# A change to a kernel

A Trainium2 kernel in raw Bass. Each change is traced through the code before it is run; then its result is given, and at the end why.

## The inputs

From the reference program:

~~~python
kernel_name = 'mk_prb_d1_jaxref_r4_eb16c9'
_drawn_inputs = setup_inputs
def setup_inputs(seed: int=0):
    np.random.seed(seed)
    _w = jnp.asarray
    def _L0_attn_setup():
        import jax, jax.numpy as jnp
        import numpy as np
        D_MODEL = 256
        STATE_DIM = 64
        BATCH = 4
        SEQ_LEN = 1024
        key = jax.random.key(seed)
        k_u, k_B, k_C = jax.random.split(key, 3)
        u = jax.random.normal(k_u, (BATCH, SEQ_LEN, D_MODEL), dtype=jnp.float32)
        log_lambda = jnp.linspace(2.94, 4.6, STATE_DIM, dtype=jnp.float32)
        B_w = jax.random.normal(k_B, (STATE_DIM, D_MODEL), dtype=jnp.float32) / np.sqrt(D_MODEL)
        C_w = jax.random.normal(k_C, (D_MODEL, STATE_DIM), dtype=jnp.float32) / np.sqrt(STATE_DIM)
        D = jnp.ones((D_MODEL,), dtype=jnp.float32)
        return {'u': u, 'log_lambda': log_lambda, 'B_w': B_w, 'C_w': C_w, 'D': D}
    _L0_attn_in = _L0_attn_setup()
    def _L0_ffn_setup():
        import jax, jax.numpy as jnp
        import numpy as np
        B, S, D, E, F = (4, 512, 256, 8, 1024)
        MIN_CAPACITY = 4
        def _make_waff():
            g = D // E
            scale = E / D
            w = np.zeros((E, D), np.float32)
            for i in range(E):
                w[i, i * g:(i + 1) * g] = scale
            return jnp.asarray(w)
        key = jax.random.key(seed)
        ks = jax.random.split(key, 6)
        inputs = jax.random.normal(ks[0], (B, S, D), dtype=jnp.float32)
        W1 = jax.random.normal(ks[1], (E, D, F), dtype=jnp.float32) * (1.0 / np.sqrt(D))
        b1 = jnp.zeros((E, F), dtype=jnp.float32)
        W2 = jax.random.normal(ks[2], (E, F, D), dtype=jnp.float32) * (1.0 / np.sqrt(F))
        b2 = jnp.zeros((E, D), dtype=jnp.float32)
        return {'inputs': inputs, 'waff': _make_waff(), 'W1': W1, 'b1': b1, 'W2': W2, 'b2': b2, 'affinity_threshold': jnp.float32(0.5)}
    _L0_ffn_in = _L0_ffn_setup()
    _d = {'L0_attn_u': _L0_attn_in['u'], 'L0_attn_log_lambda': _L0_attn_in['log_lambda'], 'L0_attn_B_w': _L0_attn_in['B_w'], 'L0_attn_C_w': _L0_attn_in['C_w'], 'L0_attn_D': _L0_attn_in['D'], 'L0_ffn_waff': _L0_ffn_in['waff'], 'L0_ffn_W1': _L0_ffn_in['W1'], 'L0_ffn_b1': _L0_ffn_in['b1'], 'L0_ffn_W2': _L0_ffn_in['W2'], 'L0_ffn_b2': _L0_ffn_in['b2'], 'L0_ffn_affinity_threshold': _L0_ffn_in['affinity_threshold']}
    _x0 = _d['L0_attn_u']
    _d['L0_attn_u'] = jax.random.normal(jax.random.fold_in(jax.random.key(seed), 1), (16, 512, 256), dtype=_x0.dtype)
    del _x0
    return _d
def setup_inputs(seed=0):
    import zlib
    import numpy as np
    out = dict(_drawn_inputs(seed))
    spreads = {'L0_attn_D': (1.0, 0.2), 'L0_ffn_b1': (0.0, 0.302), 'L0_ffn_b2': (0.0, 0.1)}
    factors = {}
    for name, (base, spread) in spreads.items():
        noise = np.random.default_rng([zlib.crc32(name.encode()), seed]).standard_normal(out[name].shape)
        drawn = base * np.exp(spread * noise) if base else spread * noise
        out[name] = jnp.asarray(drawn.astype(out[name].dtype))
    for name, factor in factors.items():
        out[name] = (out[name] * factor).astype(out[name].dtype)
    return out
~~~

## The kernel

This version passes the check below. Parts that the changes do not touch are left out, as marked.

~~~python
import concourse.bass as bass
from concourse import mybir
from contextlib import ExitStack
F32 = mybir.dt.float32
F16 = mybir.dt.float16
I32 = mybir.dt.int32
ACT = mybir.ActivationFunctionType
ALU = mybir.AluOpType
AX = mybir.AxisListType
P = 128
def moe_ssm_kernel(nc, u, log_lambda, B_w, C_w, D_w, waff, W1, b1, W2, b2, threshold, out, xn_dram, base_dram, num_dram):
    B, S, D = u.shape
    N = B_w.shape[0]
    E, _, F = W1.shape
    Q = S // P
    T = B * Q
    TE = T * E
    TOKENS = B * S
    K = D // P
    C = F // P
    W = 2 * P
    NT = TOKENS // W + E - 1
    NS = 2 * NT
    PAIRS = B // 2
    UW = K * F
    NE = N + E
    QD = Q * D
    assert N == 64 and B * E == P and K * F == C * D and PAIRS == E and NT % 2 == 1
    EPS = 1e-5
    XS = 2.0 ** 11
    NEAR = -(2.0 ** -25)
    UNITS = 2 * E
    LATE = 4
    EARLY = UNITS - LATE
    PEEL = 10
    u_v = u.rearrange("b (p q) d -> p b (q d)", q=Q)
    xn_v = xn_dram.rearrange("(b p q) d -> p b (q d)", p=P, q=Q)
    base_v = base_dram.rearrange("(b p q) d -> p b (q d)", p=P, q=Q)
    out_rows = out.rearrange("b s d -> (b s) d")
    w1_v = W1.rearrange("e (k p) f -> e p k f", p=P)
    w2_v = W2.rearrange("e (c p) d -> e p c d", p=P)
    bmax_rows = num_dram.rearrange("(r m) c -> r (m c)", m=2)[8:9, :]
    with ExitStack() as ctx:
        def sb(name, cols, dt=F32, rows=P):
            return ctx.enter_context(nc.sbuf_tensor(name, [rows, cols], dt))
        def sem(name):
            return ctx.enter_context(nc.semaphore(name))
        def part(t, off, n):
            return t[:, off:off + n]
        area = sb("area", 4 * E * UW // 2)
        ring = sb("ring", 4 * UW)
        work = sb("work", 10 * QD)
        ident = sb("ident", P)
        ones = sb("ones", P)
# ... lines 55 to 61 left out
        c_bc = sb("c_bc", D)
        b1t = sb("b1t", E * C)
        gelu_b = sb("gelu_b", E * C)
        lam = sb("lam", 4)
        lam_c = lam[:, 3:4]
        small = sb("small", 96)
        bmax = sb("bmax", 2 * E)
        rstd = sb("rstd", T)
        exps = sb("exps", UNITS, I32)
        exp_h = sb("exp_h", E, I32)
        tmp_i = sb("tmp_i", 2 * E, I32)
        wnorm = sb("wnorm", E)
        thr_bc = sb("thr_bc", 1)
        wsum = sb("wsum", UNITS + 2)
        wmax = sb("wmax", UNITS)
        scale_w = sb("scale_w", UNITS)
        inv_in = sb("inv_in", E)
        h_scale = sb("h_scale", E)
        inv_out = sb("inv_out", E)
        tri16 = sb("tri16", P, F16)
        ones16 = sb("ones16", P, F16)
        rc16 = sb("rc16", E, F16)
        w9 = sb("w9", E + 1)
        end9 = sb("end9", E + 1)
        tile_expert = sb("tile_expert", NT, I32)
        idx_x = sb("idx_x", 8, I32)
        idx_b = sb("idx_b", 8, I32)
        bits = sb("bits", 8, I32)
        search, cnt = small[:, 64:72], small[:, 72:80]
        area16 = area[:, :].bitcast(F16)
        HALF16 = 2 * E * UW
        def high(e, w, off, n):
            return area16[:, w * HALF16 + e * 2 * UW + off:w * HALF16 + e * 2 * UW + off + n]
        def low(e, w, off, n):
            return area16[:, w * HALF16 + e * 2 * UW + UW + off:w * HALF16 + e * 2 * UW + UW + off + n]
        def xn_(b):
            return part(area, b // 2 * 4 * QD + b % 2 * QD, QD)
        def xu_(b):
            return part(area, b // 2 * 4 * QD + 2 * QD + b % 2 * QD, QD)
        def xn_cols(i):
            return part(area, i * 4 * QD, 2 * QD)
        def xu_cols(i):
            return part(area, i * 4 * QD + 2 * QD, 2 * QD)
        TG = T // 4
        PLANE = TG * NS // 2
# ... lines 107 to 124 left out
        def twice(x):
            return x.bitcast(F16).rearrange("p (t two) -> p t two", two=2)
# ... lines 127 to 143 left out
        def late_at(n):
            return part(area, (UNITS - 1) * UW, UW) if n % 2 == 0 else raw_late
        def raw_at(n):
            return {14: g_bc, 15: part(area, (UNITS - 1) * UW, UW)}.get(n, raw[n % 4])
# ... lines 148 to 155 left out
        HW = C * W
        h32 = part(ring, 0, HW)
        hpar = [part(ring, HW, HW), part(ring, 2 * HW, HW)]
        hhi = [x[:, 0:HW // 2].bitcast(F16) for x in hpar]
# ... lines 160 to 166 left out
        def psum(name, cols):
            return ctx.enter_context(nc.psum_tensor(name, [P, cols], F32))
# ... lines 169 to 172 left out
        ps_num = psum("ps_num", TE)
        ps_g = psum("ps_g", TE)
        ps_bu = [ps_bu0, ps_bu1]
        AFF_AT = TE - 1
        ps_h = [ps_t[:, 0:512], ps_t[:, 512:1024], ps_y[:, 0:512], ps_y[:, 512:1024]]
        CQ = C // 4
        QW = CQ * W
        ps_x = [ps_num, ps_g]
        ps_o = ps_bu
        s = {n: sem(n) for n in (
            "p_early", "p_late", "consts", "pe_const", "dve_const", "act_const", "lam_exp",
            "x_in0", "x_in1", "x_in2", "x_in3", "x_in4", "x_in5", "x_in6", "x_in7", "x_in8",
            "w_in0", "w_in1", "w_in2", "w_in3", "w_late0", "w_late1",
            "ve_ok", "std", "rstd_ok", "xn_ok", "xt_ok", "xt_out", "bu_ok", "scan_ok", "num_ok", "y_ok", "dx_ok", "base_ok",
            "xn_out0", "xn_out1", "xn_out2", "xn_out3", "xn_out4", "xn_out5", "xn_out6", "xn_out7",
            "base_out0", "base_out1", "base_out2", "base_out3", "base_out4", "base_out5", "base_out6", "base_out7",
            "wsum_ok", "bound_ok", "wscale_ok", "whi_ok", "wlo_ok", "g_pe", "g_out", "c_ok", "b1_ok",
            "low_ok", "dve_chain", "r_pool", "bmax_ok", "bmax_out", "bmax_in", "bmax_used", "scales_ok",
            "xnorm_ok", "xroot_ok", "gelu_ok", "aff_ok", "affsum_ok", "rows_t", "aff_t", "rows_ok", "oh_ok", "counts_ok", "exp_ok", "counts_used", "tiles_ok", "sig_ok", "cap_ok",
            "search", "key_hi_ok", "hi_found", "key_lo_ok", "lo_found", "places_ok", "plane_used", "idx_ok",
            "kept_ok", "kept_t", "kept_read", "slots_ok", "kept_inv", "mask_ok",
            "gx0", "gx1", "gb0", "gb1", "sc0", "sc1", "ix", "ib", "gates", "cleared",
            "f_xt", "f_xhi", "f_xlo", "f_h", "f_gelu", "f_hhi", "f_hlo", "f_y", "f_yr", "f_ym", "f_o")}
        def zero_out(i):
            return [ps_t[:, S:S + 2 * D], ps_g[:, 0:2 * D], ps_bu0[:, 0:2 * D], ps_bu1[:, 0:2 * D]][i]
        block = ctx.enter_context(nc.Block())
        w_in = [s[f"w_in{n}"] for n in range(4)]
        base_out = [s[f"base_out{n}"] for n in range(8)]
        xn_out = [s[f"xn_out{n}"] for n in range(8)]
        def wait(eng, sm, v):
            if not (isinstance(v, int) and v <= 0):
                eng.wait_ge(sm, v)
        def every_q(x, q):
            return x.rearrange("n (p q) -> n q p", q=Q)[:, q, :]
        def unit(n):
            return n % E, n // E
        SUMS = (1, 2, 3, 4, 6, 7, 8, 9, 10, 11, 12, 14)
        HIGHS = (3, 4, 5, 6, 7, 8, 9, 11, 12, 13, 14, 15)
        def xn_free(eng, i):
            eng.wait_ge(xn_out[i], 16)
            eng.wait_ge(s["dx_ok"], 2 * (2 * i + 2))
            eng.wait_ge(s["xt_ok"], K * (2 * i + 2))
        def home_free(eng, n):
            if n >= EARLY:
                eng.wait_ge(s["kept_inv"], 1)
            if n % 2 == 1:
                eng.wait_ge(base_out[n // 2], 16)
            elif n < EARLY:
                xn_free(eng, n // 2)
        @block.sync
        def _(sp):
            def u_in(i):
                sp.dma_start(xu_cols(i).rearrange("p (b c) -> p b c", b=2), u_v[:, 2 * i:2 * i + 2, :]).then_inc(s[f"x_in{i + 1}"], 16)
# ... lines 226 to 239 left out
            def xn_store(i):
                sp.wait_ge(s["xn_ok"], 2 * i + 2)
                sp.dma_start(xn_v[:, 2 * i:2 * i + 2, :], xn_cols(i).rearrange("p (b c) -> p b c", b=2)).then_inc(xn_out[i], 16)
            def base_store(i):
                sp.wait_ge(s["base_ok"], 2 * i + 2)
                sp.dma_start(base_v[:, 2 * i:2 * i + 2, :], xu_cols(i).rearrange("p (b c) -> p b c", b=2)).then_inc(base_out[i], 16)
# ... lines 246 to 301 left out
        def _(pool):
            g = nc.gpsimd
            link_n = [0]
            def link(ins):
                link_n[0] += 1
                ins.then_inc(s["r_pool"], 1)
                pool.wait_ge(s["r_pool"], link_n[0])
# ... lines 309 to 325 left out
            def gate(before):
                wait(pool, s["gates"], before)
                g.tensor_tensor(cnt[:, 5:6], ones[:, 0:1], ones[:, 0:1], ALU.add).then_inc(s["gates"], 1)
            pool.wait_ge(s["p_late"], 4 * 16)
            for b in range(B):
# ... lines 331 to 339 left out
                last.then_inc(s["dx_ok"], 1)
            pool.wait_ge(s["sig_ok"], 1)
            cap, whole, over = small[:, 21:22], small[:, 17:18], small[:, 18:19]
            link(g.tensor_scalar(cap, small[:, 18:19], float(S), None, ALU.mult))
# ... lines 344 to 346 left out
            link(g.tensor_tensor(cap, whole, over, ALU.subtract))
            g.tensor_scalar(cap, cap, 4.0, float(S), ALU.max, ALU.min).then_inc(s["cap_ok"], 1)
            for i in range(8):
                pool.wait_ge(xn_out[i], 16)
# ... lines 351 to 363 left out
            def is_tile(j):
                return not isinstance(j, int) or 0 <= j < NT
# ... lines 366 to 380 left out
            def out_and_base(t_out, t_base, ro, rb, gate_no):
# ... lines 382 to 385 left out
                if is_tile(t_base):
                    g.tensor_copy(idx_b[:, 2 * rb:2 * rb + 2], idx_all[:, bass.ds(t_base * 2, 2)]).then_inc(s["ib"], 1)
                if is_tile(t_out):
                    for h in range(2):
# ... lines 390 to 404 left out
            def step(m, r, gate_no):
                if is_tile(m):
                    gate_no = rows_in(m, r, gate_no)
                return out_and_base(m - 7, m - 5, (r + 1) % 4, (r + 3) % 4, gate_no)
# ... lines 409 to 424 left out
            for p in range(2):
                pool.wait_ge(sc[p], 32 * ((NT + 1 - p) // 2))
        @block.scalar
        def _(act):
# ... lines 429 to 437 left out
            def deviation(i):
                cols = slice(2 * i * Q, (2 * i + 2) * Q)
                act.wait_ge(s["ve_ok"], i + 1)
                a.activation(rstd[:, cols], ve[:, cols], ACT.Sqrt).then_inc(s["std"], 1)
            def normal(b):
                act.wait_ge(s["rstd_ok"], b // 2 + 1)
                for q in range(Q):
                    t = b * Q + q
                    last = a.activation(xn_(b)[:, q * D:(q + 1) * D], xu_(b)[:, q * D:(q + 1) * D], ACT.Identity,
                                        scale=rstd[:, t:t + 1], bias=nmr[:, t:t + 1])
                last.then_inc(s["xn_ok"], 1)
            def turned(b):
                for k in range(K):
                    act.wait_ge(s["xt_ok"], K * b + k + 1)
                    wait(act, s["bu_ok"], b - 1)
                    a.copy(xnt[b % 2][:, k, :], ps_t[:, k * S:(k + 1) * S]).then_inc(s["xt_out"], 1)
            def weight_sum(n, junk):
                act.wait_ge(w_in[n % 4], 16 * (n // 4 + 1))
                wait(act, s["wsum_ok"], n)
                a.activation(junk, raw_at(n), ACT.Abs, accum_out=wsum[:, n:n + 1]).then_inc(s["wsum_ok"], 1)
            def high_part(n, src):
                e, w = unit(n)
                act.wait_ge(s["wscale_ok"], min(n, EARLY) + 1)
                if n == UNITS - 1:
                    act.wait_ge(s["wlo_ok"], n)
                home_free(act, n)
                a.activation(high(e, w, 0, UW), src, ACT.Copy, scale=scale_w[:, n:n + 1]).then_inc(s["whi_ok"], 1)
            def zero_rows(i):
                act.wait_ge(s["g_pe"], (7, 7, 7, 8)[i])
                act.wait_ge(s["wsum_ok"], EARLY + 2)
                a.copy(g_bc[:, 2 * i * D:(2 * i + 2) * D], zero_out(i)).then_inc(s["g_out"], 1)
# ... lines 469 to 472 left out
            act.wait_ge(s["p_early"], 4 * 16)
            a.activation(lam[0:N, 1:2], lam[0:N, 0:1], ACT.Exp, scale=-1.0).then_inc(s["lam_exp"], 1)
            for b in range(B):
                if b % 2 == 0 and b // 2 + 1 < PAIRS:
# ... lines 477 to 481 left out
                if b == 1:
                    act.wait_ge(s["b1_ok"], 1)
                    a.activation(small[:, 0:E], ps_g[:, 0:E], ACT.Sqrt).then_inc(s["act_const"], 1)
                    a.activation(gelu_b[:, :], b1t[:, :], ACT.Gelu).then_inc(s["gelu_ok"], 1)
                if b == 13:
                    act.wait_ge(s["xnorm_ok"], 1)
                    a.activation(sq0, xnorm, ACT.Sqrt).then_inc(s["xroot_ok"], 1)
                if b in HIGHS:
                    high_part(HIGHS.index(b), raw_at(HIGHS.index(b)))
                if b in SUMS:
                    weight_sum(SUMS.index(b), junk)
            a.activation(small[:, 62:63], lam_c, ACT.Exp)
            act.wait_ge(s["aff_ok"], 1)
            a.activation(signs, aff, ACT.Copy, accum_out=small[:, 16:17]).then_inc(s["affsum_ok"], 1)
            act.wait_ge(s["rows_t"], 1)
            a.copy(a_rows, ps_t[:, 0:S]).then_inc(s["rows_ok"], 1)
            act.wait_ge(s["aff_t"], 1)
            a.activation(small[:, 20:21], ps_num[:, AFF_AT:AFF_AT + 1], ACT.Exp, scale=-1.0 / (TOKENS * E), bias=thr_bc[:, :]).then_inc(s["exp_ok"], 1)
            a.activation(small[:, 62:63], lam_c, ACT.Gelu)
            act.wait_ge(s["dx_ok"], 2 * B)
# ... lines 502 to 504 left out
            def then(ins):
                chain[0] += 1
                ins.then_inc(s["search"], 1)
                act.wait_ge(s["search"], chain[0])
            def find(keys, digits, found, between):
                for n in range(digits):
                    then(a.activation(signs, keys, ACT.Sign, bias=bias, accum_out=total))
                    then(a.activation(above, total, ACT.Sign, bias=shift))
                    last = a.activation(bias, above, ACT.Identity, scale=-(2.0 ** (digits - 2 - n)), bias=bias)
                    if n < digits - 1:
                        then(last)
                        if between:
                            between(n)
                last.then_inc(found, 1)
            def second_half(n):
                if n == 4:
                    split_x(0, 0)
                    zero_rows(0)
                    zero_rows(1)
                if n == 5:
                    act.wait_ge(s["scales_ok"], 1)
                    step(0, 0)
                    zero_rows(2)
                    zero_rows(3)
                if n == 7:
                    step(1, 1)
                if n == 10:
                    step(2, 0)
            def split_x(j, p):
                act.wait_ge(s["f_xt"], j + 1)
                if not (isinstance(j, int) and j < 2):
                    act.wait_ge(s["f_h"], (j - 1) * 4)
                a.activation(xhi[p].rearrange("p k t -> p (k t)"), ps_x[p][:, 0:K * W], ACT.Copy,
                             scale=XS).then_inc(s["f_xhi"], 1)
            def hidden(j, between=None):
                e = act.value_load(tile_expert[0:1, bass.ds(j, 1)], min_val=0, max_val=E - 1)
                for qt in range(4):
                    act.wait_ge(s["f_h"], j * 4 + (1 + qt))
                    if not (isinstance(j, int) and j < 1):
                        act.wait_ge(s["f_hlo"], (j - 1) * 4 + (1 + qt))
                    for c in range(qt * CQ, (qt + 1) * CQ):
                        ins = a.activation(h32[:, c * W:(c + 1) * W], ps_h[qt][:, c % CQ * W:(c % CQ + 1) * W], ACT.Gelu,
                                           bias=b1t[:, bass.ds(e * C + c, 1)], scale=inv_in[:, bass.ds(e, 1)])
                    ins.then_inc(s["f_gelu"], 1)
                    if qt == 1 and between:
                        between()
            def step(j, p):
                if isinstance(j, int) and j == 0:
                    hidden(0, lambda: split_x(1, 1))
                elif isinstance(j, int) and j in (4, 5):
                    hidden(j)
                    split_x(j + 1, 1 - p)
                else:
                    split_x(j + 1, 1 - p)
                    hidden(j)
                if isinstance(j, int) and 4 <= j < 4 + LATE:
                    n = EARLY + j - 4
                    act.wait_ge(s[f"w_late{n % 2}"], 16 * ((n - EARLY) // 2 + 1))
                    high_part(n, late_at(n))
            act.wait_ge(s["key_hi_ok"], 1)
            find(key_hi, 14, s["hi_found"], None)
            act.wait_ge(s["key_lo_ok"], 1)
            find(key_hi, 16, s["lo_found"], second_half)
            for j in range(3, PEEL):
                step(j, j % 2)
            with act.Fori(PEEL // 2, NT // 2) as i:
                for p in range(2):
                    step(i * 2 + p, p)
            hidden(NT - 1)
        @block.tensor
        def _(pe):
            t = nc.tensor
            pe.wait_ge(s["consts"], 1)
            def turn(b):
                pe.wait_ge(s["xn_ok"], b + 1)
                for k in range(K):
                    wait(pe, s["xt_out"], K * (b - 1) + k + 1)
                    for q in range(Q):
                        last = t.transpose(every_q(ps_t[:, k * S:(k + 1) * S], q),
                                           xn_(b)[:, q * D + k * P:q * D + (k + 1) * P], ident[:])
                    last.then_inc(s["xt_ok"], 1)
            turn(0)
            pe.wait_ge(s["p_early"], 4 * 16)
            for k in range(K):
                t.transpose(ps_bu1[:, k * N:(k + 1) * N], st_b[:, k * P:(k + 1) * P], ident[0:N, 0:N])
            for k in range(K):
                t.transpose(ps_bu1[0:N, 128 + k * P:128 + (k + 1) * P], st_c[:, k, :], ident[:])
# ... lines 592 to 594 left out
            def states_in(b):
                pe.wait_ge(s["xt_out"], K * (b + 1))
                wait(pe, s["scan_ok"], b - 1)
                for k in range(K):
                    last = t.matmul(ps_bu[b % 2][0:NE, :], bwk[:, k, :], xnt[b % 2][:, k, :], start=(k == 0), stop=(k == K - 1))
                last.then_inc(s["bu_ok"], 1)
            def routed(b):
                pe.wait_ge(s["scan_ok"], b + 1)
                for q in range(Q):
                    last = t.transpose(ps_num[:, q * P + b * E:q * P + (b + 1) * E], every_q(hs[b % 2][N:NE, :], q),
                                       ident[N:NE, N:NE])
                last.then_inc(s["num_ok"], 1)
            def states_out(b):
                pe.wait_ge(s["scan_ok"], b + 1)
                wait(pe, s["base_ok"], b)
                for q in range(Q):
                    last = t.matmul(ps_y[:, q * D:(q + 1) * D], every_q(hs[b % 2][0:N, :], q), ct[0:N, :],
                                    start=True, stop=True)
                last.then_inc(s["y_ok"], 1)
            def constants():
                pe.wait_ge(s["p_late"], 4 * 16)
                t.matmul(ps_g[:, 128:128 + D], ones[0:E, :], st_b2, start=True, stop=True)
                t.transpose(ps_g[:, 384:384 + E * C], st_b1, ident[0:E * C, 0:E * C])
                for k in range(K):
                    last = t.matmul(ps_g[:, 0:E], ones[:], watsq[:, k * E:(k + 1) * E], start=(k == 0), stop=(k == K - 1))
                last.then_inc(s["pe_const"], 1)
            def bound(n, dst):
                return t.matmul(dst, wsum[:, n:n + 1].to_broadcast([P, P]), ident[:], start=True, stop=True)
# ... lines 623 to 639 left out
            def zero_row(e):
                n = E + e
                pe.wait_ge(w_in[n % 4], 16 * (n // 4 + 1))
                pe.wait_ge(s["gelu_ok"], 1)
                if e == 2:
                    pe.wait_ge(s["wscale_ok"], EARLY)
                if e == 4:
                    pe.wait_ge(s["counts_used"], 1)
                for c in range(C):
                    last = t.matmul(zero_out(e // 2)[:, e % 2 * D:(e % 2 + 1) * D],
# ... lines 650 to 654 left out
            routed(B - 1)
            pe.wait_ge(s["aff_ok"], 1)
            pe.wait_ge(s["xt_out"], K * B)
            for q in range(Q):
                last = t.transpose(every_q(ps_t[:, 0:S], q), aff[:, q * P:(q + 1) * P], ident[:])
            last.then_inc(s["rows_t"], 1)
            pe.wait_ge(s["affsum_ok"], 1)
            t.matmul(ps_num[:, AFF_AT:AFF_AT + 1], ones[:], small[:, 16:17], start=True, stop=True).then_inc(s["aff_t"], 1)
            states_out(B - 2)
            zero_row(2)
            def tokens_of(g):
                pe.wait_ge(s["places_ok"], g + 1)
                pe.wait_ge(s["exp_ok"], 1)
                for i in range(TG):
                    last = t.matmul(ps_num[:, g * NS:(g + 1) * NS], lo16[g][:, i, :], planes[g][:, i, :],
                                    start=(i == 0), stop=(i == TG - 1))
                last.then_inc(s["plane_used"], 1)
            pe.wait_ge(s["oh_ok"], 1)
            pe.wait_ge(s["consts"], 2)
            pe.wait_ge(s["scan_ok"], B)
            t.matmul(ps_bu0[:, 0:E], tri16[:], rc16[:], start=True, stop=True)
            t.matmul(ps_bu1[:, 0:E], ones16[:], rc16[:], start=True, stop=True).then_inc(s["counts_ok"], 1)
            states_out(B - 1)
            zero_row(3)
# ... lines 679 to 685 left out
            def kept_rows():
                pe.wait_ge(s["kept_ok"], 1)
                for q in range(Q):
                    last = t.transpose(ps_num[:, q * P:(q + 1) * P], every_q(eq_rows, q), ident[:])
                last.then_inc(s["kept_t"], 1)
            def late_bounds():
                pe.wait_ge(s["wsum_ok"], UNITS)
                for n in range(EARLY, UNITS):
                    last = bound(n, ps_g[:, (n - EARLY) * P:(n - EARLY + 1) * P])
                last.then_inc(s["bound_ok"], 1)
            def kept_slots():
                for i in range(T):
                    if i % TG == 0:
                        pe.wait_ge(s["slots_ok"], i // TG + 1)
                    last = t.matmul(ps_num[:, 0:NS], lo16[i // TG][:, i % TG, :], planes[i // TG][:, i % TG, :], start=(i == 0), stop=(i == T - 1))
                last.then_inc(s["kept_inv"], 1)
            gx = [s["gx0"], s["gx1"]]
            def rows_t(j, p, k):
                pe.wait_ge(gx[p], k * 32 + 32)
                if not (isinstance(j, int) and j < 2):
                    pe.wait_ge(s["f_xlo"], j - 1)
                for kk in range(K):
                    for h in range(2):
                        last = t.transpose(ps_x[p][:, kk * W + h * P:kk * W + (h + 1) * P],
                                           xg[p][:, h * D + kk * P:h * D + (kk + 1) * P], ident[:])
                last.then_inc(s["f_xt"], 1)
            def up_weights(j):
                e = pe.value_load(tile_expert[0:1, bass.ds(j, 1)], min_val=0, max_val=E - 1)
                return pe.snap(e * (2 * UW))
            def up(j, p, w0, between=None):
                pe.wait_ge(s["f_xlo"], j + 1)
                for qt in range(4):
                    if not (isinstance(j, int) and j < 1):
                        pe.wait_ge(s["f_gelu"], (j - 1) * 4 + (1 + qt))
                    for c in range(qt * CQ, (qt + 1) * CQ):
                        dst = ps_h[qt][:, c % CQ * W:(c % CQ + 1) * W]
                        for k in range(K):
# ... lines 723 to 726 left out
                            last = t.matmul(dst, wl, xhi[p][:, k, :], start=False, stop=(k == K - 1))
                    last.then_inc(s["f_h"], 1)
                    if qt == 1 and between:
                        between()
# ... lines 731 to 753 left out
            pe.wait_ge(s["tiles_ok"], 1)
            pe.wait_ge(s["wlo_ok"], E)
            def step(j, p, k):
                first = j if isinstance(j, int) else PEEL
                if first == 3:
                    pe.wait_ge(s["f_xlo"], 4)
                    late_bounds()
                if first not in (0, 4, 5):
                    rows_t(j + 1, 1 - p, k + p)
                if first == 0:
                    pe.wait_ge(s["rows_ok"], 1)
                    pe.wait_ge(s["base_ok"], B)
                    pe.wait_ge(s["g_out"], 1)
                    def second_rows():
                        pe.wait_ge(s["g_out"], 2)
                        rows_t(1, 1, 0)
                    up(0, 0, first_weights, second_rows)
                else:
                    up(j, p, up_weights(j))
                if first == 4:
                    pe.wait_ge(s["wscale_ok"], EARLY + 1)
                    rows_t(5, 1, 2)
                    kept_rows()
                if first == 5:
                    pe.wait_ge(s["mask_ok"], 1)
                    rows_t(6, 0, 3)
                if first > 0:
                    down(j - 1, 1 - p)
                if first == 4:
                    pe.wait_ge(s["kept_read"], 1)
                    kept_slots()
# ... lines 785 to 795 left out
        def _(dve):
            v = nc.vector
            link_n = [0]
            def link(ins):
                link_n[0] += 1
                ins.then_inc(s["dve_chain"], 1)
                dve.wait_ge(s["dve_chain"], link_n[0])
            def power_of_two(dst, src, n, exps):
                link(v.tensor_scalar(exps, src.bitcast(I32), 23, None, ALU.logical_shift_right))
                link(v.tensor_scalar(exps, exps, -1.0, 268.0, ALU.mult, ALU.add))
                link(v.tensor_scalar(exps, exps, 250.0, 4.0, ALU.min, ALU.max))
                link(v.tensor_scalar(dst.bitcast(I32), exps, 23, None, ALU.logical_shift_left))
            def moments(b):
                dve.wait_ge(s[f"x_in{b}" if b < 2 else f"x_in{b // 2 + 1}"], 16)
                for q in range(Q):
                    c = (b * Q + q) * 6
                    last = v.bn_stats(stats[:, c:c + 6], xu_(b)[:, q * D:(q + 1) * D])
                return last
            def variance(i):
                c0, c1 = 2 * i * Q, (2 * i + 2) * Q
                for c in range(c0, c1):
                    last = v.bn_aggr(mv[:, 2 * c:2 * c + 2], stats[:, c * 6:(c + 1) * 6])
                link(last)
                v.tensor_scalar(ve[:, c0:c1], mv[:, 2 * c0:2 * c1].rearrange("p (t m) -> p t m", m=2)[:, :, 1],
                                EPS, None, ALU.add).then_inc(s["ve_ok"], 1)
            def rstd_of(i):
                c0, c1 = 2 * i * Q, (2 * i + 2) * Q
                r_, v_, n_ = rstd[:, c0:c1], ve[:, c0:c1], newt[:, c0:c1]
                dve.wait_ge(s["ve_ok"], i + 1)
                dve.wait_ge(s["std"], i + 1)
                link(v.reciprocal(r_, r_))
                link(v.scalar_tensor_tensor(out=n_, in0=r_, scalar=-0.5, in1=r_, op0=ALU.mult, op1=ALU.mult))
                link(v.tensor_tensor(n_, n_, v_, ALU.mult))
                link(v.scalar_tensor_tensor(out=r_, in0=n_, scalar=1.5, in1=r_, op0=ALU.add, op1=ALU.mult))
                v.scalar_tensor_tensor(out=nmr[:, c0:c1], in0=mv[:, 2 * c0:2 * c1].rearrange("p (t m) -> p t m", m=2)[:, :, 0],
                                       scalar=-1.0, in1=r_, op0=ALU.mult, op1=ALU.mult).then_inc(s["rstd_ok"], 1)
            def states(b):
                dve.wait_ge(s["bu_ok"], b + 1)
                wait(dve, s["y_ok"], b - 1)
                v.tensor_tensor_scan(hs[b % 2][0:NE, :], lam_c[0:NE, :].to_broadcast([NE, S]), ps_bu[b % 2][0:NE, :], 0.0,
                                     ALU.mult, ALU.add).then_inc(s["scan_ok"], 1)
            def add_y(b):
                dve.wait_ge(s["y_ok"], b + 1)
                dve.wait_ge(s["dx_ok"], 2 * b + 2)
                v.tensor_tensor(xu_(b), ps_y[:, :], xu_(b), ALU.add).then_inc(s["base_ok"], 1)
            def scale_from(n, count, sums):
                m, ex = wmax[:, n:n + count], exps[:, n:n + count]
                link(v.tensor_reduce(m, sums.rearrange("p (n c) -> p n c", c=P), AX.X, ALU.max))
                link(v.tensor_scalar(ex, m.bitcast(I32), 23, None, ALU.logical_shift_right))
                link(v.tensor_scalar(ex, ex, -1.0, 268.0, ALU.mult, ALU.add))
                link(v.tensor_scalar(ex, ex, 250.0, 4.0, ALU.min, ALU.max))
                v.tensor_scalar(scale_w[:, n:n + count].bitcast(I32), ex, 23, None,
                                ALU.logical_shift_left).then_inc(s["wscale_ok"], 1)
            def weight_scales(n):
                dve.wait_ge(s["bound_ok"], n + 1)
                scale_from(n, 1, ps_g[:, 0:P])
            def late_scales():
                dve.wait_ge(s["bound_ok"], EARLY + 1)
                scale_from(EARLY, LATE, ps_g[:, 0:LATE * P])
            def low_part(n, src):
                e, w = unit(n)
                dve.wait_ge(s["whi_ok"], n + 1)
                home_free(dve, n)
                v.scalar_tensor_tensor(out=low(e, w, 0, UW), in0=src, scalar=scale_w[:, n:n + 1], in1=high(e, w, 0, UW),
                                       op0=ALU.mult, op1=ALU.subtract).then_inc(s["wlo_ok"], 1)
            late_order = (12, 14, 13, 15)
            def largest(n):
                dve.wait_ge(w_in[n % 4], 16 * (n // 4 + 1))
                dve.wait_ge(s["wsum_ok"], EARLY + list(late_order).index(n))
                v.tensor_reduce(wsum[:, n:n + 1], raw_at(n), AX.X, ALU.max, apply_absolute_value=True).then_inc(s["wsum_ok"], 1)
            def te(x):
                return x.rearrange("p (t e) -> p t e", e=E)
            def et(x):
                return x.rearrange("p (e t) -> p t e", e=E)
            def bt_(x):
                return x.rearrange("p (t a) -> p t a", a=1).to_broadcast([P, T, E])
            def be_(x):
                return x.rearrange("p (a e) -> p a e", a=1).to_broadcast([P, T, E])
# ... lines 874 to 889 left out
            def setup():
                dve.wait_ge(s["pe_const"], 2)
                v.tensor_copy(c_bc[:, :], ps_g[:, 128:128 + D])
                v.tensor_copy(b1t[:, :], ps_g[:, 384:384 + E * C]).then_inc(s["b1_ok"], 1)
                dve.wait_ge(s["b1_ok"], 1)
                v.tensor_reduce(bmax[:, 0:E], b1t[:, :].rearrange("p (e c) -> p e c", c=C), AX.X, ALU.max,
                                apply_absolute_value=True).then_inc(s["bmax_ok"], 1)
            def w_norms():
                dve.wait_ge(s["act_const"], 1)
                link(v.tensor_scalar(small[:, 8:16], small[:, 0:8], 1e-30, None, ALU.max))
                link(v.reciprocal(small[:, 24:32], small[:, 8:16]))
                v.tensor_tensor(small[:, 32:40], small[:, 24:32], ps_g[:, 0:E], ALU.mult).then_inc(s["dve_const"], 1)
                dve.wait_ge(s["dve_const"], 2)
                link(v.tensor_tensor(small[:, 8:16], small[:, 0:8], small[:, 32:40], ALU.add))
                link(v.tensor_scalar(wnorm[:, :], small[:, 8:16], 0.5, None, ALU.mult))
            def square_norms():
                var = mv[:, :].rearrange("p (b q m) -> p b q m", q=Q, m=2)[:, :, :, 1]
                link(v.tensor_tensor(newt[:, :], rstd[:, :], rstd[:, :], ALU.mult))
                v.tensor_tensor(xnorm.rearrange("p (q b) -> p b q", q=Q), newt[:, :].rearrange("p (b q) -> p b q", q=Q), var,
                                ALU.mult).then_inc(s["xnorm_ok"], 1)
            def norms():
                dve.wait_ge(s["xroot_ok"], 1)
                dve.wait_ge(s["xnorm_ok"], 1)
                link(v.tensor_scalar(sq1, sq0, 1e-30, None, ALU.max))
                link(v.reciprocal(ratio, sq1))
                link(v.tensor_tensor(sq1, ratio, xnorm, ALU.mult))
                link(v.tensor_tensor(ratio, sq1, sq0, ALU.add))
                link(v.tensor_scalar(xnorm, ratio, 0.5 * float(D) ** 0.5, None, ALU.mult))
            def denominators():
                link(v.tensor_tensor(te(den), bt_(xnorm), be_(wnorm[:, :]), ALU.mult))
                link(v.tensor_scalar(den, den, 1e-9, None, ALU.add))
                weight_scales(SUMS.index(B - 2))
                link(v.reciprocal(rden, den))
# ... lines 923 to 953 left out
            dve.wait_ge(s["num_ok"], B)
            v.tensor_tensor(aff, ps_num[:, 0:TE], rden, ALU.mult).then_inc(s["aff_ok"], 1)
            dve.wait_ge(s["aff_ok"], 1)
            link(v.tensor_reduce(rowmax, te(aff), AX.X, ALU.max))
            link(v.tensor_tensor(te(gap), te(aff), bt_(rowmax), ALU.subtract))
            dve.wait_ge(s["exp_ok"], 1)
            link(v.tensor_scalar(small[:, 17:18], small[:, 20:21], 1.0, None, ALU.add))
            v.reciprocal(small[:, 18:19], small[:, 17:18]).then_inc(s["sig_ok"], 1)
            link(v.scalar_tensor_tensor(out=te(pick), in0=te(gap), scalar=NEAR, in1=be_(order),
                                        op0=ALU.is_ge, op1=ALU.mult))
            link(v.tensor_reduce(best, te(pick), AX.X, ALU.max))
            dve.wait_ge(s["rows_ok"], 1)
            cap = small[:, 21:22]
            link(v.tensor_scalar(eq_rows, a_rows, 0.0, 0.0, ALU.is_ge, ALU.add, accum_out=cnt[:, 2:3]))
            dve.wait_ge(s["cap_ok"], 1)
            sign, kth, kneg = small[:, 22:23], small[:, 23:24], small[:, 17:18]
            link(v.tensor_tensor(kneg, cnt[:, 2:3], cap, ALU.is_lt))
# ... lines 971 to 980 left out
            so_far = scan_e.rearrange("p (e t) -> p e t", e=E)[:, :, T - 1]
            v.tensor_copy(rc16[:], so_far).then_inc(s["oh_ok"], 1)
            add_y(B - 2)
            dve.wait_ge(s["key_hi_ok"], 1)
            link(v.tensor_scalar(key_i, eq_rows.bitcast(I32), 0xFFFF, None, ALU.bitwise_and))
            v.tensor_copy(low_half, key_i).then_inc(s["low_ok"], 1)
            dve.wait_ge(s["counts_ok"], 1)
            n_e, t_incl, adj, tiles_e = small[:, 0:8], small[:, 24:32], small[:, 32:40], small[:, 48:56]
            link(v.tensor_copy(end9[:, 1:E + 1], ps_bu1[:, 0:E]))
# ... lines 990 to 997 left out
            link(v.tensor_tensor(n_e, ps_bu0[:, 0:E], w9[:, 0:E], ALU.subtract))
            v.scalar_tensor_tensor(out=adj, in0=adj, scalar=float(W), in1=n_e, op0=ALU.mult, op1=ALU.add).then_inc(s["counts_used"], 1)
            dve.wait_ge(s["counts_used"], 1)
            link(v.tensor_tensor(pos4.rearrange("p (e t) -> p e t", e=E), scan_e.rearrange("p (e t) -> p e t", e=E),
                                 adj.rearrange("p (e a) -> p e a", a=1).to_broadcast([P, E, T]), ALU.add))
# ... lines 1003 to 1007 left out
            def both(x):
                return x.rearrange("p (t a) -> p t a", a=1).to_broadcast([P, T, 2])
# ... lines 1010 to 1013 left out
            def pairs(x):
                return x.rearrange("p t (j two) -> p t j two", two=2)
            def of(x, n):
                return x.rearrange("p t (a two) -> p t a two", a=1).to_broadcast([P, TG, n // 2, 2])
            def places(g):
                def row(n):
                    return iota16[:, 0:n].rearrange("p (a j two) -> p a j two", a=1, two=2).to_broadcast([P, TG, n // 2, 2])
# ... lines 1021 to 1023 left out
                if g == 3:
                    dve.wait_ge(s["rows_t"], 1)
                    dve.wait_ge(s["affsum_ok"], 1)
                link(v.tensor_tensor(pairs(planes[g]), row(NS), of(hi16[:, cols, :], NS), ALU.is_equal))
                if g == 0:
# ... lines 1029 to 1052 left out
            link(v.tensor_scalar(te_f, te_f, float(E - 1), None, ALU.min))
            v.tensor_copy(tile_expert[:, :], te_f).then_inc(s["tiles_ok"], 1)
            def kept():
                dve.wait_ge(s["lo_found"], 1)
# ... lines 1057 to 1072 left out
            def kept_places():
                dve.wait_ge(s["kept_t"], 1)
                v.tensor_tensor(te(gap), te(ps_num[:, 0:S]), et(oh), ALU.mult).then_inc(s["kept_read"], 1)
                dve.wait_ge(s["kept_read"], 1)
                link(v.tensor_reduce(kept_tok.rearrange("p (b q) -> p q b", q=Q), gap.rearrange("p (q b e) -> p q b e", q=Q, e=E),
                                     AX.X, ALU.add))
                link(v.tensor_copy(mtok16, both(kept_tok)))
                dve.wait_ge(s["plane_used"], 4)
                for i in range(4):
                    v.tensor_tensor(pairs(planes[i]), pairs(planes[i]), of(mtok16[:, i * TG:(i + 1) * TG, :], NS),
                                    ALU.mult).then_inc(s["slots_ok"], 1)
            def kept_mask():
                dve.wait_ge(s["kept_inv"], 1)
                dve.wait_ge(s["idx_ok"], 1)
                v.tensor_scalar(mask_slot, ps_num[:, 0:NS], 0.5, None, ALU.is_ge).then_inc(s["mask_ok"], 1)
            def tile_scales():
                ex_in = exps[:, 0:E]
                link(v.tensor_scalar(tmp_i[:, 0:E], ex_in, -1.0, 254.0 - 11.0, ALU.mult, ALU.add))
                link(v.tensor_scalar(tmp_i[:, 0:E], tmp_i[:, 0:E], 1.0, None, ALU.max))
                v.tensor_scalar(inv_in[:, :].bitcast(I32), tmp_i[:, 0:E], 23, None, ALU.logical_shift_left).then_inc(s["scales_ok"], 1)
                dve.wait_ge(s["scales_ok"], 1)
                link(v.scalar_tensor_tensor(out=small[:, 48:56], in0=inv_in[:, :], scalar=float(D) * 2.0 ** 15 * XS,
                                            in1=bmax[:, E:2 * E], op0=ALU.mult, op1=ALU.add))
                power_of_two(h_scale[:, :], small[:, 48:56], E, exp_h[:, :])
            def out_scales(e0, e1, scaled):
                dve.wait_ge(s["wscale_ok"], scaled)
                t_ = tmp_i[:, e0:e1]
                link(v.scalar_tensor_tensor(out=t_, in0=exps[:, E + e0:E + e1], scalar=-1.0, in1=exp_h[:, e0:e1],
                                            op0=ALU.mult, op1=ALU.subtract))
                link(v.tensor_scalar(t_, t_, 381.0, None, ALU.add))
                link(v.tensor_scalar(t_, t_, 1.0, 254.0, ALU.max, ALU.min))
                link(v.tensor_scalar(inv_out[:, e0:e1].bitcast(I32), t_, 23, None, ALU.logical_shift_left))
            gb = [s["gb0"], s["gb1"]]
            sc = [s["sc0"], s["sc1"]]
            def x_low(j, p):
                dve.wait_ge(s["f_xhi"], j + 1)
                v.scalar_tensor_tensor(out=xlo[p].rearrange("p k t -> p (k t)"), in0=ps_x[p][:, 0:K * W], scalar=XS,
                                       in1=xhi[p].rearrange("p k t -> p (k t)"), op0=ALU.mult,
                                       op1=ALU.subtract).then_inc(s["f_xlo"], 1)
            def h_parts(j, p):
                e = dve.value_load(tile_expert[0:1, bass.ds(j, 1)], min_val=0, max_val=E - 1)
                for qt in range(4):
                    cs = slice(qt * QW, (qt + 1) * QW)
                    dve.wait_ge(s["f_gelu"], j * 4 + (1 + qt))
                    if qt == 0 and not (isinstance(j, int) and j < 2):
                        dve.wait_ge(s["f_y"], j - 1)
                    v.tensor_scalar(hhi[p][:, cs], h32[:, cs], h_scale[:, bass.ds(e, 1)], None,
                                    ALU.mult).then_inc(s["f_hhi"], 1)
                    dve.wait_ge(s["f_hhi"], j * 4 + (1 + qt))
                    v.scalar_tensor_tensor(out=hlo[p][:, cs], in0=h32[:, cs], scalar=h_scale[:, bass.ds(e, 1)],
                                           in1=hhi[p][:, cs], op0=ALU.mult, op1=ALU.subtract).then_inc(s["f_hlo"], 1)
            halves = [slice(h * D, (h + 1) * D) for h in range(2)]
            def drained(j, p):
                e = dve.value_load(tile_expert[0:1, bass.ds(j, 1)], min_val=0, max_val=E - 1)
                dve.wait_ge(s["f_y"], j + 1)
                if not (isinstance(j, int) and j < 2):
                    dve.wait_ge(s["f_o"], j - 1)
                for hs_ in halves:
                    last = v.scalar_tensor_tensor(out=yr[p][:, hs_], in0=ps_o[p][:, hs_], scalar=inv_out[:, bass.ds(e, 1)],
                                                  in1=g_bc[:, bass.ds(e * D, D)], op0=ALU.mult, op1=ALU.subtract)
                last.then_inc(s["f_yr"], 1)
            def result(j, p, k):
                dve.wait_ge(s["f_yr"], j + 1)
                dve.wait_ge(gb[p], k * 32 + 32)
                for h, hs_ in enumerate(halves):
                    last = v.scalar_tensor_tensor(out=yr[p][:, hs_], in0=yr[p][:, hs_],
                                                  scalar=mask_slot[:, bass.ds(j * 2 + h, 1)], in1=bg[p][:, hs_],
                                                  op0=ALU.mult, op1=ALU.add)
                last.then_inc(s["f_ym"], 1)
                dve.wait_ge(s["f_ym"], j + 1)
                if not (isinstance(k, int) and k == 0):
                    dve.wait_ge(sc[p], k * 32)
                v.tensor_tensor(og[p].rearrange("p (h d) -> p h d", h=2), yr[p].rearrange("p (h d) -> p h d", h=2),
                                c_bc[:, :].rearrange("p (a d) -> p a d", a=1).to_broadcast([P, 2, D]),
                                ALU.add).then_inc(s["f_o"], 1)
            def step(j, p, k):
                x_low(j + 1, 1 - p)
                h_parts(j, p)
                if isinstance(j, int) and j < 4 + LATE:
                    low_part(EARLY + j - 4, late_at(EARLY + j - 4))
                result(j - 3, 1 - p, k - 2 + p)
                drained(j - 1, 1 - p)
            def zero_sum():
                dve.wait_ge(s["g_out"], PAIRS // 2)
                t_ = part(work, 2 * TE, 4 * D)
                link(v.tensor_tensor(t_, g_bc[:, 0:4 * D], g_bc[:, 4 * D:8 * D], ALU.add))
                link(v.tensor_tensor(t_[:, 0:2 * D], t_[:, 0:2 * D], t_[:, 2 * D:4 * D], ALU.add))
                link(v.tensor_tensor(t_[:, 0:D], t_[:, 0:D], t_[:, D:2 * D], ALU.add))
                v.tensor_tensor(c_bc[:, :], c_bc[:, :], t_[:, 0:D], ALU.add).then_inc(s["c_ok"], 1)
                dve.wait_ge(s["c_ok"], 1)
# ... lines 1163 to 1185 left out
            h_parts(3, 1)
            dve.wait_ge(s["f_yr"], 2)
            out_scales(E // 2, E, EARLY + 1)
            kept_places()
# ... lines 1190 to 1210 left out
_INS = ["L0_attn_u", "L0_attn_log_lambda", "L0_attn_B_w", "L0_attn_C_w", "L0_attn_D", "L0_ffn_waff",
        "L0_ffn_W1", "L0_ffn_b1", "L0_ffn_W2", "L0_ffn_b2", "L0_ffn_affinity_threshold"]
def kernel(**inputs):
# ... lines 1214 to 1218 left out
    for name in _INS:
# ... lines 1220 to 1223 left out
        args.append(nc.dram_tensor(name, a.shape, F32, kind="ExternalInput").ap())
    shape = inputs["L0_attn_u"].shape
    out = nc.dram_tensor("out", shape, F32, kind="ExternalOutput").ap()
    rows = [shape[0] * shape[1], shape[2]]
    xn = nc.dram_tensor("xn_rows", rows, F32).ap()
    base = nc.dram_tensor("base_rows", rows, F32).ap()
    num = nc.dram_tensor("router_rows", [shape[0] * inputs["L0_ffn_waff"].shape[0], shape[1]], F32).ap()
# ... lines 1231 to 1234 left out
~~~

## The check

Each version is built for the chip and then run in the instruction-level simulator with its race detector on. The run must end, and the outputs must be finite and agree with the reference within bounds. A version can fail by a data race, a semaphore race, a deadlock, NaN or inf, wrong values, a read of memory that it has not written, or a refusal by the build. The simulator fills memory that was never written with NaN and refuses most reads of bytes that still belong to an earlier tile.

## Change 1, to the kernel above

~~~diff
--- before.py
+++ after.py
@@ -33,6 +33,7 @@
     LATE = 4
     EARLY = UNITS - LATE
     PEEL = 10
+    BOTH = 3
     u_v = u.rearrange("b (p q) d -> p b (q d)", q=Q)
     xn_v = xn_dram.rearrange("(b p q) d -> p b (q d)", p=P, q=Q)
     base_v = base_dram.rearrange("(b p q) d -> p b (q d)", p=P, q=Q)
@@ -77,6 +78,7 @@
         scale_w = sb("scale_w", UNITS)
         inv_in = sb("inv_in", E)
         h_scale = sb("h_scale", E)
+        h_act = sb("h_act", 4 * E)
         inv_out = sb("inv_out", E)
         tri16 = sb("tri16", P, F16)
         ones16 = sb("ones16", P, F16)
@@ -188,11 +190,11 @@
             "base_out0", "base_out1", "base_out2", "base_out3", "base_out4", "base_out5", "base_out6", "base_out7",
             "wsum_ok", "bound_ok", "wscale_ok", "whi_ok", "wlo_ok", "g_pe", "g_out", "c_ok", "b1_ok",
             "low_ok", "dve_chain", "r_pool", "bmax_ok", "bmax_out", "bmax_in", "bmax_used", "scales_ok",
-            "xnorm_ok", "xroot_ok", "gelu_ok", "aff_ok", "affsum_ok", "rows_t", "aff_t", "rows_ok", "oh_ok", "counts_ok", "exp_ok", "counts_used", "tiles_ok", "sig_ok", "cap_ok",
+            "xnorm_ok", "xroot_ok", "gelu_ok", "aff_ok", "affsum_ok", "rows_t", "aff_t", "rows_ok", "oh_ok", "counts_ok", "exp_ok", "counts_used", "tiles_ok", "sig_ok", "cap_ok", "h_act_ok",
             "search", "key_hi_ok", "hi_found", "key_lo_ok", "lo_found", "places_ok", "plane_used", "idx_ok",
             "kept_ok", "kept_t", "kept_read", "slots_ok", "kept_inv", "mask_ok",
             "gx0", "gx1", "gb0", "gb1", "sc0", "sc1", "ix", "ib", "gates", "cleared",
-            "f_xt", "f_xhi", "f_xlo", "f_h", "f_gelu", "f_hhi", "f_hlo", "f_y", "f_yr", "f_ym", "f_o")}
+            "f_xt", "f_xhi", "f_xlo", "f_h", "f_gelu", "f_hhi", "f_hfirst", "f_hlo", "f_y", "f_yr", "f_ym", "f_o")}
         def zero_out(i):
             return [ps_t[:, S:S + 2 * D], ps_g[:, 0:2 * D], ps_bu0[:, 0:2 * D], ps_bu1[:, 0:2 * D]][i]
         block = ctx.enter_context(nc.Block())
@@ -536,7 +538,7 @@
                     act.wait_ge(s["f_h"], (j - 1) * 4)
                 a.activation(xhi[p].rearrange("p k t -> p (k t)"), ps_x[p][:, 0:K * W], ACT.Copy,
                              scale=XS).then_inc(s["f_xhi"], 1)
-            def hidden(j, between=None):
+            def hidden(j, p, between=None):
                 e = act.value_load(tile_expert[0:1, bass.ds(j, 1)], min_val=0, max_val=E - 1)
                 for qt in range(4):
                     act.wait_ge(s["f_h"], j * 4 + (1 + qt))
@@ -546,17 +548,22 @@
                         ins = a.activation(h32[:, c * W:(c + 1) * W], ps_h[qt][:, c % CQ * W:(c % CQ + 1) * W], ACT.Gelu,
                                            bias=b1t[:, bass.ds(e * C + c, 1)], scale=inv_in[:, bass.ds(e, 1)])
                     ins.then_inc(s["f_gelu"], 1)
+                    if not isinstance(j, int) or j >= BOTH:
+                        act.wait_ge(s["f_y"], j - 1)
+                        act.wait_ge(s["f_gelu"], j * 4 + (1 + qt))
+                        cs = slice(qt * QW, (qt + 1) * QW)
+                        a.activation(hhi[p][:, cs], h32[:, cs], ACT.Copy, scale=h_act[:, bass.ds(e * 4 + qt, 1)]).then_inc(s["f_hhi"], 1)
                     if qt == 1 and between:
                         between()
             def step(j, p):
                 if isinstance(j, int) and j == 0:
-                    hidden(0, lambda: split_x(1, 1))
+                    hidden(0, 0, lambda: split_x(1, 1))
                 elif isinstance(j, int) and j in (4, 5):
-                    hidden(j)
+                    hidden(j, p)
                     split_x(j + 1, 1 - p)
                 else:
                     split_x(j + 1, 1 - p)
-                    hidden(j)
+                    hidden(j, p)
                 if isinstance(j, int) and 4 <= j < 4 + LATE:
                     n = EARLY + j - 4
                     act.wait_ge(s[f"w_late{n % 2}"], 16 * ((n - EARLY) // 2 + 1))
@@ -565,12 +572,13 @@
             find(key_hi, 14, s["hi_found"], None)
             act.wait_ge(s["key_lo_ok"], 1)
             find(key_hi, 16, s["lo_found"], second_half)
+            act.wait_ge(s["h_act_ok"], 1)
             for j in range(3, PEEL):
                 step(j, j % 2)
             with act.Fori(PEEL // 2, NT // 2) as i:
                 for p in range(2):
                     step(i * 2 + p, p)
-            hidden(NT - 1)
+            hidden(NT - 1, 0)
         @block.tensor
         def _(pe):
             t = nc.tensor
@@ -1094,6 +1102,8 @@
                 link(v.scalar_tensor_tensor(out=small[:, 48:56], in0=inv_in[:, :], scalar=float(D) * 2.0 ** 15 * XS,
                                             in1=bmax[:, E:2 * E], op0=ALU.mult, op1=ALU.add))
                 power_of_two(h_scale[:, :], small[:, 48:56], E, exp_h[:, :])
+                v.tensor_copy(h_act[:, :].rearrange("p (e c) -> p e c", c=4),
+                              h_scale[:, :].rearrange("p (e a) -> p e a", a=1).to_broadcast([P, E, 4])).then_inc(s["h_act_ok"], 1)
             def out_scales(e0, e1, scaled):
                 dve.wait_ge(s["wscale_ok"], scaled)
                 t_ = tmp_i[:, e0:e1]
@@ -1116,9 +1126,12 @@
                     dve.wait_ge(s["f_gelu"], j * 4 + (1 + qt))
                     if qt == 0 and not (isinstance(j, int) and j < 2):
                         dve.wait_ge(s["f_y"], j - 1)
-                    v.tensor_scalar(hhi[p][:, cs], h32[:, cs], h_scale[:, bass.ds(e, 1)], None,
-                                    ALU.mult).then_inc(s["f_hhi"], 1)
-                    dve.wait_ge(s["f_hhi"], j * 4 + (1 + qt))
+                    if isinstance(j, int) and j < BOTH:
+                        v.tensor_scalar(hhi[p][:, cs], h32[:, cs], h_scale[:, bass.ds(e, 1)], None,
+                                        ALU.mult).then_inc(s["f_hfirst"], 1)
+                        dve.wait_ge(s["f_hfirst"], j * 4 + (1 + qt))
+                    else:
+                        dve.wait_ge(s["f_hhi"], (j - BOTH) * 4 + (1 + qt))
                     v.scalar_tensor_tensor(out=hlo[p][:, cs], in0=h32[:, cs], scalar=h_scale[:, bass.ds(e, 1)],
                                            in1=hhi[p][:, cs], op0=ALU.mult, op1=ALU.subtract).then_inc(s["f_hlo"], 1)
             halves = [slice(h * D, (h + 1) * D) for h in range(2)]
~~~

### Trace

1. Hunks in order.
   - `BOTH = 3` is a constant.
   - `h_act` is a new SBUF tensor, `4 * E` = 32 fp32 columns, 128 B per partition.
   - Semaphores `h_act_ok` and `f_hfirst` are added.
   - ACT `hidden(j, p, between)` gains, for `j >= BOTH`, waits on `f_y` and `f_gelu` and a Copy from `h32` into `hhi[p]` that increments `f_hhi`.
   - The calls in ACT `step` pass `p`.
   - ACT waits `h_act_ok` before `for j in range(3, PEEL)`. The final call becomes `hidden(NT - 1, 0)`.
   - DVE `tile_scales` adds a broadcast copy from `h_scale` to `h_act`.
   - DVE `h_parts` keeps its own `hhi` write for `j < BOTH`, now on `f_hfirst`. Otherwise it waits on `f_hhi` at `(j - BOTH) * 4 + (1 + qt)`.

2. Sizes. B=16, S=512, D=256, E=8, F=1024 give K=2, C=8, W=256, NT = 8192/256 + 7 = 39, CQ=2, QW=512 and HW=2048. `hhi[p]` is 1024 fp32 columns viewed as 2048 fp16. `cs` ends at 4*512 = 2048, inside both `hhi` and `h32`. The index `e * 4 + qt` peaks at 7*4+3 = 31, the last of 32 columns. Growth is 128 B, and the SBUF total cannot be formed because lines 55 to 61 are left out. Semaphores listed come to roughly 120, under the 256 on the core, of which some are reserved.

3. Is the new ACT operand legal? `a.activation(hhi[p][:, cs], h32[:, cs], ACT.Copy, scale=h_act[:, bass.ds(e * 4 + qt, 1)])` has SBUF input and fp16 SBUF output. `high_part` already issues Copy with a [P,1] scale, and the Gelu already takes `inv_in[:, bass.ds(e, 1)]` with a register offset. The skill states the scale may be a per-partition pointer and that copy sits in every table set. The fp16 offset `qt*512` elements is aligned. The operand is legal.

4. Who writes `h_act`, and before what read? `power_of_two(h_scale...)` ends with a `link`, so DVE waits for `h_scale` to complete. Then `v.tensor_copy(h_act[:, :].rearrange("p (e c) -> p e c", c=4), ...to_broadcast([P, E, 4]))` writes all 32 columns, shapes [P,8,4] on both sides. Column `e*4+c` holds `h_scale[e]`, which is what `e * 4 + qt` reads. ACT reads first at tile 3, after `act.wait_ge(s["h_act_ok"], 1)`. Tiles 0, 1 and 2 run inside `second_half` with j < 3 and never touch it.

5. Could the `h_act_ok` wait hang? ACT has by then passed `scales_ok` at n == 5. After the `scales_ok` increment `tile_scales` waits only on `scales_ok` itself and its own links, so the copy follows without needing ACT. Both `f_hhi` and `h_act_ok` therefore get a live producer. No cycle here.

6. Count `f_hhi`. ACT increments once per quarter from tile 3.
   - Tile 3: values 1 to 4; DVE waits (3-3)*4+1..4 = 1..4.
   - Tile 20: ACT brings it to 69..72; DVE waits 17*4+1..4 = 69..72.
   - Tile 38: 141..144; DVE waits 35*4+1..4 = 141..144.

   In loop form `j` is `i * 2 + p`, so `not isinstance(j, int)` selects the ACT copy on ACT and the else branch on DVE. The split agrees, since the loop starts at 10. `f_hfirst` counts 1..12 over tiles 0..2 and is waited at `j * 4 + (1 + qt)`, also 1..12. Each semaphore has increments from one engine only, so no wait can be met by the wrong engine's increment.

7. Does another engine wait on `f_hhi` with the old numbering? Among printed lines only `h_parts` waits on it. The matching `up` waits only on `f_xlo`, not `f_xhi`. The body of `down` (inside lines 731 to 753) is left out, so its wait is not printed; a wait there on `f_hhi` at the old values would reach past 144 and stall. The printed text does not show one.

8. Is `hhi[p]` free when ACT overwrites it? For j=3, p=1: the last users are DVE's `hhi[1]` write and `hlo` read of tile 1, and PE `down(1)`. ACT waits `f_y` >= 2, which covers down(0) and down(1). For `h32` it also waited `f_hlo` >= 2*4+1 = 9, past tile 1's last value of 8; DVE reaches that `f_hlo` only after waiting `f_hfirst` for the same quarters. For j=4, p=0: `f_hlo` >= 13 covers tile 2's 12, and `f_y` >= 3 covers down(2). For j=20 the pattern is `f_y` >= 19 (downs 0..18) and `f_hlo` >= 77. Ordered.

9. Does ACT read its own Gelu output safely? The Copy waits `f_gelu` >= `j * 4 + (1 + qt)`, the increment on the second of the two Gelus of the quarter. The skill says ScalarE's queue is strict FIFO, and the first Gelu of the quarter precedes the one counted; DVE's `hlo` read of the same columns rests on the same increment. `e` comes from the same `value_load`.

10. Is `h32` overwritten too soon? Tile j+1's Gelu of quarter qt waits `f_hlo` >= j*4+1+qt. That `hlo` op ran after `f_hhi` for the same quarter, so ACT's Copy has finished reading and DVE has finished reading. The chain closes for the added reader without another wait.

11. New cycle through `f_y`? ACT in tile j needs down(j-2). PE's step j-1 runs `down(j - 2, ...)`, and `up(j)` comes in step j, so the `f_h` value that ACT already waited for is issued after that down. The Trainium skill states MATMULs complete in program order, so the `f_y` wait is already met. At j=3, down(1) is in PE step 2. At j=4 and 5 PE moves `rows_t` and `kept_rows` after `up`, yet still runs down(j-2) in the step before.

12. ACT order at tiles 4 and 5: `hidden(j, p)` then `split_x(j+1)`. DVE's `x_low(j+1)` precedes `h_parts(j)`, so DVE waits for `split_x`. `hidden(4)` waits on DVE only for tile 3's `f_hlo`, not for anything of tile 4, so ACT goes through and DVE follows. From tile 6 `split_x` comes first. The last call has NT-1 = 38, even, and passes p=0, agreeing with the parity used elsewhere.

13. Values. The old `hhi` was `h32 * h_scale` rounded to fp16; the Copy computes the same product with the same power-of-two factor in fp32. `hlo` is still formed from the stored `hhi`, so any rounding difference is carried by `hlo`.

14. Weighing. Counts, scale bytes, buffer reuse and engine order all close on printed lines. The riskiest new access is ACT's cross-engine write of `hhi[p]`; `act.wait_ge(s["f_y"], j - 1)` together with the `f_hlo` wait closes it against readers, and `dve.wait_ge(s["f_hhi"], (j - BOTH) * 4 + (1 + qt))` closes the read after it. What remains open is the unprinted wait in `down`. The forecast is a pass.

Verdict before the run: it passes the check (chance of passing: 88 in 100).

### Result

The version passed the check. It also gave the right result on a Trainium2 chip.

## Why change 1 passed

A near version failed with a semaphore race:

~~~text
SemaphoreRace: Activation (I-1561) increments semaphore 211:f_hhi from 12 to 13 and is not ordered after DVE (I-9629)'s wait for it >= 10, which can be met by DVE (I-9627) (incremented it to 10) and also by this update: on hardware the wait may pass after either.
~~~

From that version to this one (the hunks that bear on the fault; 3 others are left out):

~~~diff
--- before.py
+++ after.py
@@ -190,9 +191,9 @@
             "wsum_ok", "bound_ok", "wscale_ok", "whi_ok", "wlo_ok", "g_pe", "g_out", "c_ok", "b1_ok",
             "low_ok", "dve_chain", "r_pool", "bmax_ok", "bmax_out", "bmax_in", "bmax_used", "scales_ok",
-            "xnorm_ok", "xroot_ok", "gelu_ok", "aff_ok", "affsum_ok", "rows_t", "aff_t", "rows_ok", "oh_ok", "counts_ok", "exp_ok", "counts_used", "tiles_ok", "sig_ok", "cap_ok",
+            "xnorm_ok", "xroot_ok", "gelu_ok", "aff_ok", "affsum_ok", "rows_t", "aff_t", "rows_ok", "oh_ok", "counts_ok", "exp_ok", "counts_used", "tiles_ok", "sig_ok", "cap_ok", "h_act_ok",
             "search", "key_hi_ok", "hi_found", "key_lo_ok", "lo_found", "places_ok", "plane_used", "idx_ok",
             "kept_ok", "kept_t", "kept_read", "slots_ok", "kept_inv", "mask_ok",
             "gx0", "gx1", "gb0", "gb1", "sc0", "sc1", "ix", "ib", "gates", "cleared",
-            "f_xt", "f_xhi", "f_xlo", "f_h", "f_gelu", "f_hhi", "f_hlo", "f_y", "f_yr", "f_ym", "f_o")}
+            "f_xt", "f_xhi", "f_xlo", "f_h", "f_gelu", "f_hhi", "f_hfirst", "f_hlo", "f_y", "f_yr", "f_ym", "f_o")}
         def zero_out(i):
             return [ps_t[:, S:S + 2 * D], ps_g[:, 0:2 * D], ps_bu0[:, 0:2 * D], ps_bu1[:, 0:2 * D]][i]
@@ -552,5 +553,5 @@
                         act.wait_ge(s["f_gelu"], j * 4 + (1 + qt))
                         cs = slice(qt * QW, (qt + 1) * QW)
-                        a.activation(hhi[p][:, cs], h32[:, cs], ACT.Copy, scale=h_scale[:, bass.ds(e, 1)]).then_inc(s["f_hhi"], 1)
+                        a.activation(hhi[p][:, cs], h32[:, cs], ACT.Copy, scale=h_act[:, bass.ds(e * 4 + qt, 1)]).then_inc(s["f_hhi"], 1)
                     if qt == 1 and between:
                         between()
@@ -1125,6 +1129,8 @@
                     if isinstance(j, int) and j < BOTH:
                         v.tensor_scalar(hhi[p][:, cs], h32[:, cs], h_scale[:, bass.ds(e, 1)], None,
-                                        ALU.mult).then_inc(s["f_hhi"], 1)
-                    dve.wait_ge(s["f_hhi"], j * 4 + (1 + qt))
+                                        ALU.mult).then_inc(s["f_hfirst"], 1)
+                        dve.wait_ge(s["f_hfirst"], j * 4 + (1 + qt))
+                    else:
+                        dve.wait_ge(s["f_hhi"], (j - BOTH) * 4 + (1 + qt))
                     v.scalar_tensor_tensor(out=hlo[p][:, cs], in0=h32[:, cs], scalar=h_scale[:, bass.ds(e, 1)],
                                            in1=hhi[p][:, cs], op0=ALU.mult, op1=ALU.subtract).then_inc(s["f_hlo"], 1)
~~~

The easiest place to break was the handover of `hhi` from DVE (tiles 0 to 2) to ACT (tile 3 on). In the near version both engines incremented `f_hhi`: DVE took it to 12, and ACT's first Copy, tile 3 quarter 0, from 12 to 13. That Copy had waited `f_hlo` >= 2*4+1 = 9, which proves only that DVE finished tile 2's quarter 0. DVE's wait for >= 10 belongs to quarter 1 of tile 2, so nothing ordered ACT's increment after it. The message says exactly this: the wait could be met by DVE I-9627 or by Activation I-1561. The rule, from the message, is that an increment able to meet another engine's wait in place of the increment that the wait counts must be ordered after that wait.

Here DVE's own writes go to `f_hfirst` (1 to 12, `dve.wait_ge(s["f_hfirst"], j * 4 + (1 + qt))`), and `f_hhi` is ACT's alone, waited as `(j - BOTH) * 4 + (1 + qt)`: 1 to 4 at tile 3 and 141 to 144 at tile 38. Each wait has one incrementing engine. Reuse of `hhi[p]` stays ordered by ACT's `f_y` >= `j - 1` and its `f_hlo` wait: at tile 3, 2 and 9, past tile 1's last `f_hlo` of 8.

The trace in hindsight. Step 6 decided it: one incrementing engine per semaphore, with counts that match at tiles 3, 20 and 38. Step 8 closed the buffer reuse, and its 9, 13 and 77 recount correctly. Step 7 is false where it says `up` "waits only on `f_xlo`": from tile 1 `up` also waits on `f_gelu`. Its conclusion, that among the printed lines only `h_parts` waits on `f_hhi`, holds; lines 723 to 726 of `up` are left out. The same step left open an unprinted wait in `down`; the pass shows that no wait there on `f_hhi` stalls. Steps 8 and 11 also rest on `down` incrementing `f_y` once per tile, which the printed `f_y` waits support but whose increment is left out.

To carry over. When a buffer's writer moves from one engine to another partway through a loop, check that the completion semaphore is not incremented by both, or that the new engine's first increment cannot also meet a wait of the old numbering; if the new engine gets a semaphore of its own, recount the waits from the new zero.
